# A change to a kernel

A Trainium2 kernel in raw Bass. Each change is traced through the code before it is run; then its result is given, and at the end why.

## The inputs

From the reference program:

~~~python
kernel_name = 'mk_conv_preact_d4_conv_nchw256_r2_007c32'
~~~

The reference program's inputs, by name, type and shape:

~~~text
x: float32 [2, 128, 48, 48]
L0_conv_pw_w: float32 [128, 128]
L0_conv_off_w: float32 [18, 128]
L0_conv_off_b: float32 [18]
L0_conv_dw_w: float32 [128, 3, 3]
L1_conv_w1: float32 [32, 128]
L1_conv_b1: float32 [32]
L1_conv_gamma: float32 [32]
L1_conv_beta: float32 [32]
L1_conv_w2: float32 [6272, 32]
L1_conv_b2: float32 [6272]
L2_conv_w_om: float32 [27, 128, 3, 3]
L2_conv_b_om: float32 [27]
L2_conv_w_dc: float32 [128, 128, 3, 3]
L2_conv_b_dc: float32 [128]
L3_conv_Wq: float32 [128, 128]
L3_conv_Wk: float32 [128, 128]
L3_conv_Wv: float32 [128, 128]
L3_conv_Wo: float32 [128, 128]
~~~

## The kernel

This version passes the check below. Parts that the changes do not touch are left out, as marked.

~~~python
from contextlib import ExitStack
import numpy as np
import concourse.bass as bass
from concourse import mybir
F32 = mybir.dt.float32
BF16 = mybir.dt.bfloat16
I32 = mybir.dt.int32
ALU = mybir.AluOpType
ACT = mybir.ActivationFunctionType
AX = mybir.AxisListType
B, C, H, W = 2, 128, 48, 48
S = H * W
N = B * S
GROUP = 4
ROWS = 8
CH = ROWS * W
NCH = S // CH
BANK = 512
K2 = 9
PW = 50
# ... lines 21 to 30 left out
RO = 32
# ... lines 32 to 39 left out
RP = 3 * RED
WQ = 4
HEADS, HD = 8, 16
NH = B * HEADS
KT = S // 128
QC = CH
# ... lines 46 to 57 stand in the diff
    def link(self, ins):
        self.count += 1
        ins.then_inc(self.sem, 1)
        self.eng.wait_ge(self.sem, self.base + self.count)
def semaphores(ctx, nc, prefix, names):
    return {n: ctx.enter_context(nc.semaphore(f"{prefix}_{n}")) for n in names.split()}
GN_SEMS = "stats means var std norm gchain "
def norm_vector(nc, dve, s, t, write, stats=None, loaded=None):
    chain = Chain(dve, s["gchain"])
# ... lines 67 to 75 left out
        last = nc.vector.bn_aggr(t["mv"][:, b, :], t["bst"][:, b, 0:stats, :].rearrange("p q e -> p (q e)"))
    chain.link(last)
    chain.link(nc.vector.tensor_tensor(t["msq"][:, :], t["mv"][:, :, 0], t["mv"][:, :, 0], ALU.mult))
    nc.vector.tensor_tensor(t["mv"][:, :, 1], t["mv"][:, :, 1], t["msq"][:, :], ALU.add).then_inc(s["stats"], 1)
# ... lines 80 to 89 left out
    nc.tensor.matmul(t["ps"][:, 0, 0:2 * B], t["gavg"][:, :], t["mv"][:, :, :].rearrange("p b e -> p (b e)"),
                     start=True, stop=True).then_inc(s["means"], 1)
# ... lines 92 to 94 left out
def window(img, b, r, ky, kx):
    at = (ROWS * r + ky) * PW + kx
# ... lines 97 to 100 left out
def sampling_layer(nc, g, modulated):
    TURNS = B * TILES // SLOTS
    with ExitStack() as ctx:
        def sb(name, shape, dt=F32):
            return ctx.enter_context(nc.sbuf_tensor(f"l{2 * modulated}_{name}", shape, dt))
        s = semaphores(ctx, nc, f"l{2 * modulated}", SAMPLE_SEMS)
        t = g
        ps = g["ps"]
# ... lines 109 to 127 left out
        else:
            wk = sb("wk", [128, K2, 128])
            offw, offb = g["off_w"], g["off_b"]
            xg = sb("xg", [128, N])
# ... lines 132 to 136 left out
        with nc.Block() as block:
# ... lines 138 to 146 left out
                        pool.sem_inc(s["passed"], 1)
# ... lines 148 to 252 left out
            def _(dve):
# ... lines 254 to 305 left out
                def sum_corners(turn, slot):
                    i = turn * SLOTS + slot
                    for gr in range(GROUPS):
                        dve.wait_ge(s["first_corner"], GROUPS * i + (gr + 1))
                        for j in range(1, 4):
                            for k in range(gr * GK, (gr + 1) * GK):
                                last = nc.vector.scalar_tensor_tensor(
# ... lines 313 to 408 left out
def involution_layer(nc, g):
    with ExitStack() as ctx:
        def sb(name, shape, dt=F32):
            return ctx.enter_context(nc.sbuf_tensor(f"l1_{name}", shape, dt))
        s = semaphores(ctx, nc, "l1", INV_SEMS)
        ps = g["ps"]
        xg = sb("xg", [128, N])
# ... lines 416 to 424 left out
        first = sb("first", [RP, 2, CH], BF16)
# ... lines 426 to 429 left out
        RING = K7
        ACC = 7
        PAIRS = B * NCH // 2
        TP, RW = 2 * TAPS, 2 * K7
# ... lines 434 to 449 left out
        with nc.Block() as block:
# ... lines 451 to 508 left out
            def _(dve):
# ... lines 510 to 541 left out
                def into_x(c):
                    xt = g["x"][:, bass.ds(c * CH, CH)]
                    nc.vector.tensor_tensor(xt, ps[:, ACC, 0:CH], xt, ALU.add).then_inc(s["added"], 1)
                STEPS = {2: (take_rest, 0), 5: (third_part, 0), 8: (take_rest, 1), 11: (third_part, 1)}
                def rows(pair, b, r2, first=False, last=False):
                    for row in range(RW):
                        half, ky = divmod(row, K7)
                        if row in STEPS and not last:
                            step, h = STEPS[row]
                            step(pair * 2 + (2 + h), h)
                        for kx in range(K7):
                            if kx == kind(row - 2)[2][0]:
                                dve.wait_ge(s["acc_mm"], pair * RW + (row + 1))
                            elif kx in ADDS_READING and not (first and row < 2):
                                dve.wait_ge(s["psum"], pair * pool_adds(RW) + (pool_adds(row - 2) + ADDS_READING[kx]))
                            dve.wait_ge(s["wgt_mm"], pair * TP + (row * K7 + kx + 1))
                            src = flat[:, bass.ds(b * IN + r2 * (2 * ROWS * IW) + (half * ROWS + ky) * IW,
                                                  ROWS * IW)] \
                                .rearrange("p (r w) -> p r w", w=IW)[:, :, kx:kx + W]
                            nc.vector.tensor_tensor(
                                prod[:, row % 2, kx, :].rearrange("p (r w) -> p r w", w=W),
                                ps[:, kx, 0:CH].rearrange("p (r w) -> p r w", w=W), src, ALU.mult) \
                                .then_inc(s["products"], 1)
                        if kind(row)[1]:
                            dve.wait_ge(s["products"], pair * TP + (row * K7 + K7 - 1 + RING))
                            nc.vector.tensor_tensor(prod[:, row % 2, 5, :], prod[:, row % 2, 5, :],
                                                    prod[:, row % 2, 4, :], ALU.add).then_inc(s["dsum"], 1)
                        if row == 1 and not first:
                            dve.wait_ge(s["acc_mm"], pair * RW + 2)
                            into_x(pair * 2 - 1)
                        if row == K7 + 1:
                            dve.wait_ge(s["acc_mm"], pair * RW + (K7 + 2))
                            into_x(pair * 2)
# ... lines 575 to 584 left out
            def _(pe):
# ... lines 586 to 595 left out
                def weights(pair, row, kx):
                    tap, k = row * K7 + kx, row * K7 % TAPS + kx
                    at = bass.ds(pair * (2 * CH) + (row // K7) * CH, CH)
# ... lines 599 to 603 left out
                def add(pair, row):
                    pe.wait_ge(s["psum"], pair * pool_adds(RW) + pool_adds(row + 1))
                    pe.wait_ge(s["dsum"], pair * vector_adds(RW) + vector_adds(row + 1))
                    pe.wait_ge(s["products"], pair * TP + ((row + 1) * K7 + RING))
# ... lines 608 to 614 left out
                def rows(pair, first):
                    pe.wait_ge(s["prepared"], pair * 2 + 2)
                    for row in range(RW):
                        for kx in range(K7):
                            weights(pair, row, kx)
                            if kx == ADD_AT and not (first and row < 2):
                                add(pair, row - 2)
                rows(0, True)
                with pe.Fori(1, PAIRS) as pair:
# ... lines 624 to 632 stand in the diff
            return ctx.enter_context(nc.sbuf_tensor(f"l3_{name}", shape, dt))
        s = semaphores(ctx, nc, "l3", ATT_SEMS)
        ps = g["ps"]
        xg = sb("xg", [128, N])
        part = sb("part", [128, B, 2, 3, S], BF16)
        rest = sb("rest", [128, 2, CH])
        v_all = sb("v_all", [128, NH, KT, HD])
        v_s = sb("v_s", [128, 2, KT, 32])
# ... lines 641 to 679 stand in the diff
        with nc.Block() as block:
            @block.sync
            def _(sp):
                def store(b):
                    for side in range(2):
                        sp.wait_ge(s["split"], (2 * b + side + 1) * NCH)
                        for p in range(3):
# ... lines 687 to 726 stand in the diff
            @block.gpsimd
            def _(pool):
                chain = Chain(pool, s["pchain"])
                chain.link(nc.gpsimd.memset(v_s[:, :, :, HD:32], 0.0))
                chain.link(nc.gpsimd.memset(ks[KROWS:KROWS + MROWS, :, :], 1.0))
                chain.link(nc.gpsimd.memset(o_s[:, :], 1.0))
                chain.link(nc.gpsimd.tensor_copy(identb[:, :], g["ident"][:, :]))
                nc.gpsimd.memset(v_s[:, :, :, HD:HD + 1], 1.0).then_inc(s["const"], 1)
                for b in range(B):
                    for side in range(2):
                        for r in range(NCH):
                            n = (2 * b + side) * NCH + r
                            pool.wait_ge(s["part2"], 2 * n + 2)
# ... lines 740 to 790 stand in the diff
                norm_scalar(nc, act, s, g)
                for b in range(B):
                    for side in range(2):
                        for r in range(NCH):
                            n = (2 * b + side) * NCH + r
                            act.wait_ge(s["proj"], n + 1)
# ... lines 797 to 847 stand in the diff
                    return nc.vector.tensor_scalar(xg[:, b * S:(b + 1) * S], g["x"][:, b * S:(b + 1) * S],
                                                   mean, rstd, ALU.subtract, ALU.mult)
                norm_vector(nc, dve, s, g, write, stats=TILES)
                for b in range(B):
                    for side in range(2):
                        for r in range(NCH):
                            n = (2 * b + side) * NCH + r
                            p0, p1 = (part[:, b, side, i, r * CH:(r + 1) * CH] for i in range(2))
                            dve.wait_ge(s["part1"], n + 1)
                            if n >= 2:
                                dve.wait_ge(s["split"], n - 1)
                            nc.vector.scalar_tensor_tensor(rest[:, n % 2, :], ps[:, n % 2, 0:CH],
                                                           HD ** -0.5 if side == 0 else 1.0, p0,
# ... lines 861 to 925 stand in the diff
                norm_tensor(nc, pe, s, g)
                for b in range(B):
                    pe.wait_ge(s["norm"], b + 1)
                    for side in range(2):
                        for r in range(NCH):
                            n = (2 * b + side) * NCH + r
                            if n >= 2:
                                pe.wait_ge(s["part2"], 2 * n - 3)
                            nc.tensor.matmul(ps[:, n % 2, 0:CH], g["wqk"][:, side, :],
                                             xg[:, b * S + r * CH:b * S + (r + 1) * CH],
# ... lines 936 to 1063 stand in the diff
    ("w1", [128, RP]), ("b1", [RP, 1]), ("gamma", [RP, 1]), ("beta", [RP, 1]),
    ("w2", [WQ * RED, TAPS * C // WQ]), ("b2", [TAPS, C]),
    ("w_om", [128, K2, RO]), ("b_om", [OT * RO, 1]), ("w_dc", [128, K2, 128]), ("b_dc", [128, 1]),
    ("wqk", [128, 2, 128]), ("wv", [128, 128]), ("wo", [128, 128]),
]
FIRST = 7
def load_first(sp, g):
    for b in range(B):
        sp.dma_start(g["x"][:, b * S:(b + 1) * S], g["in_x"][b, :, :]).then_inc(g["x_loaded"][b], 16)
    for name, shape in CONSTS[:FIRST]:
        sp.dma_start(g[name][:], g["consts"][name]).then_inc(g["first_loaded"], 16)
def load_rest(sp, g):
    for name, shape in CONSTS[FIRST:]:
        sp.dma_start(g[name][:], g["consts"][name]).then_inc(g["rest_loaded"], 16)
def split_weights(nc, dve, g):
    dve.wait_ge(g["rest_loaded"], 16 * (len(CONSTS) - FIRST))
    chain = Chain(dve, g["split"])
# ... lines 1081 to 1108 left out
        g["ps"] = ctx.enter_context(nc.psum_tensor("ps", [128, 8, BANK], F32))
# ... lines 1110 to 1127 left out
def lay_out(i):
# ... lines 1129 to 1131 left out
    base = np.stack([pos[:, :, None] // W - 1 + tap // 3, pos[:, :, None] % W - 1 + tap % 3], -1)
# ... lines 1133 to 1169 left out
~~~

## The check

Each version is built for the chip and then run in the instruction-level simulator with its race detector on. The run must end, and the outputs must be finite and agree with the reference within bounds. A version can fail by a data race, a semaphore race, a deadlock, NaN or inf, wrong values, a read of memory that it has not written, or a refusal by the build. The simulator fills memory that was never written with NaN and refuses most reads of bytes that still belong to an earlier tile. The race detector takes semaphore waits and drains, with what follows from them, as order. Queue order serves between TensorE's matmuls and transposes, except in the row-tile case below; on another engine it does not order a compute instruction's write after an earlier compute instruction's read, whatever the distance. It also counts as data races, when nothing orders them, two engines on one PSUM bank and 32-partition quadrant, reads included; two matmuls from different row tiles of one tiling mode into one bank and quadrant; and two Pool instructions in which different Q7 cores both read or both write the same 16 partitions, the cores being counted from each operand's start partition. A wait on an engine's compute instruction covers its earlier compute instructions. Most reads of SBUF or PSUM bytes last written under another tensor's name are refused, padding included.

## Change 1, to the kernel above

~~~diff
--- before.py
+++ after.py
@@ -46,12 +46,23 @@
 NQC = S // QC
 CHUNKS = NH * NQC
 CT = 4
-AHEAD = CT + 1
+BATCHES = CHUNKS // CT
+V_TILES = N // 128
+WPB = KT // 2
+WINDOWS = BATCHES * WPB
+WPC = 9
+WIDES = 4
+ALL_WIDES = CHUNKS * WPC
+LEAD = (CT + 1) * WPC
+ROWS_WARM = (14, 23, 32, 41)
+ROWS_AT = (0, 3, 5, 7)
+TURN_AT = 2
+Z_AT = (0, 1, 2, 3, 4, 5, 6, 7)
+ST_RING, AB, AB_RING, AV = 3, 3, 2, 7
 Q_PARTS = (0, 0, 0, 1, 1, 2)
 K_PARTS = (0, 1, 2, 0, 1, 0)
 KROWS = len(Q_PARTS) * HD
 MROWS = 3
-ERING = 3
 class Chain:
     def __init__(self, eng, sem):
         self.eng, self.sem, self.count, self.base = eng, sem, 0, 0
@@ -624,9 +635,39 @@
                     rows(pair, False)
                 add(PAIRS, -2)
                 add(PAIRS, -1)
-ATT_SEMS = GN_SEMS + ("const proj part1 part2 split v_mm v_all stored kmax0 kmax1 key0 key1 query0 query1 query2 "
-                      "v_slot st_mm exp av_mm a_mm max negmax nsplit rows_mm rows o_sb ot_mm ochain out z_in "
-                      "zt_mm zt z_mm z_added saved pchain passed")
+ATT_SEMS = GN_SEMS + ("const proj part1 part2 split stored kmax0 kmax1 key0 key1 query0 query1 query2 "
+                      "v_slot st_full st_free ab_full ab_free av_mm negmax nsplit o_sb ochain z_in "
+                      "saved pchain")
+class Entries:
+    def __init__(self):
+        self.st, self.ab = {}, {}
+        for n in range(LEAD):
+            self.ab["max", n] = len(self.ab)
+            if n < V_TILES:
+                self.st["value", n] = len(self.st)
+            if n in ROWS_WARM:
+                self.st["rows", ROWS_WARM.index(n)] = len(self.st)
+        for w in range(WINDOWS):
+            gb, at = divmod(w, WPB)
+            if at == TURN_AT and gb:
+                self.ab["turn", gb - 1] = len(self.ab)
+            if gb == BATCHES - 1 and at in Z_AT:
+                self.st["z", Z_AT.index(at)] = len(self.st)
+            for j in range(WIDES):
+                if wide_of(w, j) < ALL_WIDES:
+                    self.ab["max", wide_of(w, j)] = len(self.ab)
+                for i in (2 * j, 2 * j + 1):
+                    self.st["score", w, i] = len(self.st)
+            if gb == BATCHES - 1 and at in Z_AT:
+                self.ab["z", Z_AT.index(at)] = len(self.ab)
+            if at in ROWS_AT and gb < BATCHES - 1:
+                self.st["rows", (gb + 1) * CT + ROWS_AT.index(at)] = len(self.st)
+        self.ab["turn", BATCHES - 1] = len(self.ab)
+        for c in range(len(Z_AT), B * NCH):
+            self.st["z", c] = len(self.st)
+            self.ab["z", c] = len(self.ab)
+def wide_of(w, j):
+    return LEAD + WIDES * w + j
 def attention_layer(nc, g, out):
     with ExitStack() as ctx:
         def sb(name, shape, dt=F32):
@@ -641,39 +682,45 @@
         qs = sb("qs", [KROWS + MROWS, 3, CT * QC], BF16)
         ks = sb("ks", [KROWS + MROWS, 2, S], BF16)
         ka = sb("ka", [KROWS, 2, S], BF16)
-        e = sb("e", [128, ERING, CT, QC])
-        mx = sb("mx", [128, 2, 3, NQC])
+        e = sb("e", [128, 2, 2 * CT, QC])
+        mx = sb("mx", [128, 2, 3, 3])
         nm = sb("nm", [128, 2, 3])
         nr = sb("nr", [128, 2, 3])
         nsp = sb("nsp", [128, 2, 3, MROWS], BF16)
         identb = sb("identb", [128, 128], BF16)
         o_s = sb("o_s", [128, QC])
         rec = sb("rec", [128, 3, CT])
-        o_t = sb("o_t", [128, CT + CHUNKS, 3, HD])
         z_in = sb("z_in", [128, 2, 3, C])
         z_t = sb("z_t", [128, 2, CH])
+        o_t = xg[:, :].rearrange("p (g i d) -> p g i d", i=3, d=HD)
         stack = nc.dram_tensor("qk_parts", [2 * 3 * B * 128, S], BF16).ap()
-        ST, AB, AV, MISC = 0, 3, 6, 7
-        RING = 3
         kmax = [s["kmax0"], s["kmax1"]]
         key = [s["key0"], s["key1"]]
         query = [s["query0"], s["query1"], s["query2"]]
         KEY_LOADS = 16 * len(K_PARTS)
-        PIECES = [[(0, 0, 0, CT * QC)],
-                  [(0, CT * QC, 0, S - CT * QC), (1, 0, S - CT * QC, 2 * CT * QC - S)],
-                  [(1, 2 * CT * QC - S, 0, CT * QC)]]
-        BATCHES = len(PIECES)
-        PAIRS = NH // 2
-        UNITS = CT * KT
-        V_TILES = N // 128
-        ROWS_AT = (1, 6, 10, 15)
-        TURN_AT = 3
-        Z_AT = {5 + 2 * c: c for c in range(NCH)}
-        def z_banks(c):
-            return (AB if c < NCH else ST + c % 2), AB + 1 + c % 2
+        no = Entries()
+        def pieces(gb):
+            at = 0
+            while at < CT * QC:
+                head, q0 = divmod(gb * CT * QC + at, S)
+                n = min(CT * QC - at, S - q0)
+                yield head, q0, at, n
+                at += n
+        QUERY_LOADS = [16 * len(Q_PARTS) * len(list(pieces(gb))) for gb in range(BATCHES)]
+        def query_total(gb):
+            return sum(QUERY_LOADS[gb % 3:gb + 1:3])
+        def last_batch(head):
+            return ((head + 1) * NQC - 1) // CT
+        def last_chunk(c):
+            b, r = divmod(c, NCH)
+            return ((b + 1) * HEADS - 1) * NQC + r
+        def st_bank(n):
+            return n % ST_RING
+        def ab_bank(n):
+            return AB + 2 * (n % AB_RING)
         def gather_heads(engine, c):
             b, r = divmod(c, NCH)
-            g0 = CT + b * HEADS * NQC + r
+            g0 = b * HEADS * NQC + r
             return engine.tensor_copy(
                 z_in[:, c % 2, :, :].rearrange("p i (h d) -> p i h d", d=HD),
                 o_t[:, g0:g0 + (HEADS - 1) * NQC + 1:NQC, :, :].rearrange("p h i d -> p i h d"))
@@ -687,40 +734,40 @@
                             r0 = (side * 3 + p) * B * 128 + b * 128
                             sp.dma_start(stack[r0:r0 + 128, :], part[:, b, side, p, :]).then_inc(s["stored"], 16)
                     sp.wait_ge(s["stored"], 16 * 3 * 2 * (b + 1))
-                def keys(n, tile, slot, sem):
+                def keys(n, tile, sem):
                     for i, p in enumerate(K_PARTS):
-                        sp.dma_start(tile[HD * i:HD * (i + 1), slot, :],
-                                     stack[bass.ds(n * HD + (3 + p) * B * 128, HD), :]).then_inc(sem[slot], 16)
-                def queries(m, k):
-                    for head, q0, at, n in PIECES[k]:
+                        r0 = (3 + p) * B * 128 + n * HD
+                        sp.dma_start(tile[HD * i:HD * (i + 1), n % 2, :], stack[r0:r0 + HD, :]) \
+                            .then_inc(sem[n % 2], 16)
+                def queries(gb):
+                    for head, q0, at, n in pieces(gb):
                         for i, p in enumerate(Q_PARTS):
-                            sp.dma_start(qs[HD * i:HD * (i + 1), k, at:at + n],
-                                         stack[bass.ds(m * (2 * HD) + (head * HD + p * B * 128), HD), q0:q0 + n]) \
-                                .then_inc(query[k], 16)
+                            r0 = p * B * 128 + head * HD
+                            sp.dma_start(qs[HD * i:HD * (i + 1), gb % 3, at:at + n], stack[r0:r0 + HD, q0:q0 + n]) \
+                                .then_inc(query[gb % 3], 16)
                 store(0)
-                queries(0, 0)
-                keys(0, ka, 0, kmax)
-                queries(0, 1)
-                keys(0, ks, 0, key)
-                keys(1, ka, 1, kmax)
-                keys(1, ks, 1, key)
-                queries(0, 2)
+                queries(0)
+                keys(0, ka, kmax)
+                queries(1)
+                keys(0, ks, key)
+                keys(1, ka, kmax)
+                keys(1, ks, key)
+                queries(2)
                 store(1)
-                with sp.Fori(0, PAIRS - 1) as m:
-                    sp.wait_ge(s["a_mm"], m * (2 * NQC * KT) + NQC * KT)
-                    keys(m * 2 + 2, ka, 0, kmax)
-                    sp.wait_ge(s["st_mm"], m * (BATCHES * UNITS) + UNITS)
-                    queries(m + 1, 0)
-                    sp.wait_ge(s["a_mm"], m * (2 * NQC * KT) + 2 * NQC * KT)
-                    keys(m * 2 + 3, ka, 1, kmax)
-                    sp.wait_ge(s["st_mm"], m * (BATCHES * UNITS) + 2 * UNITS)
-                    keys(m * 2 + 2, ks, 0, key)
-                    queries(m + 1, 1)
-                    sp.wait_ge(s["st_mm"], m * (BATCHES * UNITS) + 3 * UNITS)
-                    queries(m + 1, 2)
-                    keys(m * 2 + 3, ks, 1, key)
+                for gb in range(BATCHES):
+                    for n in range(2, NH):
+                        if (NQC * (n - 1) * WPC - LEAD) // (WIDES * WPB) == gb - 1:
+                            sp.wait_ge(s["ab_full"], no.ab["max", NQC * (n - 1) * WPC - 1] + 1)
+                            keys(n, ka, kmax)
+                    if gb and gb + 2 < BATCHES:
+                        sp.wait_ge(s["st_full"], no.st["score", gb * WPB - 1, 2 * CT - 1] + 1)
+                        queries(gb + 2)
+                    for n in range(2, NH):
+                        if last_batch(n - 2) == gb - 1:
+                            sp.wait_ge(s["st_full"], no.st["score", gb * WPB - 1, 2 * CT - 1] + 1)
+                            keys(n, ks, key)
                 for c in range(B * NCH):
-                    sp.wait_ge(s["z_added"], c + 1)
+                    sp.wait_ge(s["ab_free"], no.ab["z", c] + 1)
                     b, r = divmod(c, NCH)
                     sp.dma_start(out[b, :, r * CH:(r + 1) * CH], g["x"][:, c * CH:(c + 1) * CH]).then_inc(s["saved"], 16)
                 sp.wait_ge(s["saved"], 16 * B * NCH)
@@ -740,51 +787,39 @@
                             nc.gpsimd.tensor_tensor(part[:, b, side, 2, r * CH:(r + 1) * CH], rest[:, n % 2, :],
                                                     part[:, b, side, 1, r * CH:(r + 1) * CH], ALU.subtract) \
                                 .then_inc(s["split"], 1)
-                def take_v(n, slot):
-                    nc.gpsimd.tensor_copy(
-                        v_s[:, slot, :, 0:HD],
-                        v_all[:, :, :, :].rearrange("p n t d -> p (n t d)")[:, bass.ds(n * (KT * HD), KT * HD)]
-                        .rearrange("p (t d) -> p t d", d=HD)).then_inc(s["v_slot"], 1)
-                def split_max(ga, slot):
+                pool.wait_ge(s["const"], 1)
+                def take_v(n):
+                    nc.gpsimd.tensor_copy(v_s[:, n % 2, :, 0:HD], v_all[:, n, :, :]).then_inc(s["v_slot"], 1)
+                def split_max(ga):
+                    slot = ga % 2
                     pool.wait_ge(s["negmax"], ga + 1)
-                    pool.sem_inc(s["passed"], 1)
+                    if ga >= 2:
+                        pool.wait_ge(s["st_full"], no.st["rows", ga - 2] + 1)
                     n1, n2, n3 = (nsp[:, slot, :, i] for i in range(3))
                     chain.link(nc.gpsimd.tensor_copy(n1, nm[:, slot, :]))
                     chain.link(nc.gpsimd.tensor_tensor(nr[:, slot, :], nm[:, slot, :], n1, ALU.subtract))
-                    pool.sem_inc(s["passed"], 1)
                     chain.link(nc.gpsimd.tensor_copy(n2, nr[:, slot, :]))
                     nc.gpsimd.tensor_tensor(n3, nr[:, slot, :], n2, ALU.subtract).then_inc(s["nsplit"], 1)
-                for ga in range(AHEAD):
-                    if ga >= 2:
-                        pool.wait_ge(s["rows_mm"], ga - 1)
-                    split_max(ga, ga % 2)
-                pool.wait_ge(s["v_all"], V_TILES)
-                pool.wait_ge(s["const"], 1)
-                pool.sem_inc(s["passed"], 1)
-                take_v(0, 0)
-                def pair(m, last):
-                    for k in range(BATCHES):
-                        if k == 0 or (k == 2 and not last):
-                            pool.wait_ge(s["av_mm"], m * (BATCHES * KT) + (k * KT + ERING))
-                            pool.sem_inc(s["passed"], 1)
-                            take_v(m * 2 + 1 + k // 2, 1 - k // 2)
-                        for i in range(CT):
-                            ahead = k * CT + i + AHEAD
-                            if not (last and ahead >= 2 * NQC):
-                                pool.wait_ge(s["rows_mm"], m * (2 * NQC) + (ahead - 1))
-                                split_max(m * (2 * NQC) + ahead, ahead % 2)
-                start = chain.count
-                with pool.Fori(0, PAIRS - 1) as m:
-                    chain.base = m * (3 * 2 * NQC)
-                    pair(m, False)
-                links = chain.count - start
-                assert links == 3 * 2 * NQC
-                chain.base, chain.count = 0, start + links * (PAIRS - 1)
-                pair(PAIRS - 1, True)
-                pool.wait_ge(s["out"], PAIRS * BATCHES // B + 2)
-                for c in range(NCH):
+                for ga in range(CT):
+                    split_max(ga)
+                pool.wait_ge(s["st_free"], no.st["value", V_TILES - 1] + 1)
+                take_v(0)
+                take_v(1)
+                split_max(CT)
+                for gb in range(BATCHES):
+                    for i in range(CT):
+                        ga = gb * CT + CT + 1 + i
+                        if ga < CHUNKS:
+                            split_max(ga)
+                        if i == 0:
+                            for n in range(2, NH):
+                                if last_batch(n - 2) == gb - 1:
+                                    pool.wait_ge(s["av_mm"], gb * WPB)
+                                    take_v(n)
+                for c in range(len(Z_AT)):
+                    pool.wait_ge(s["ab_free"], no.ab["turn", last_chunk(c) // CT] + 1)
                     if c >= 2:
-                        pool.wait_ge(s["zt_mm"], c - 1)
+                        pool.wait_ge(s["st_full"], no.st["z", c - 2] + 1)
                     gather_heads(nc.gpsimd, c).then_inc(s["z_in"], 1)
             @block.scalar
             def _(act):
@@ -797,51 +832,54 @@
                             nc.scalar.activation(part[:, b, side, 0, r * CH:(r + 1) * CH], ps[:, n % 2, 0:CH],
                                                  ACT.Copy, scale=HD ** -0.5 if side == 0 else 1.0) \
                                 .then_inc(s["part1"], 1)
-                def take_values(n):
+                act.wait_ge(s["const"], 1)
+                def take_value(n):
                     b, t = divmod(n, TILES)
-                    act.wait_ge(s["v_mm"], n + 1)
+                    at = no.st["value", n]
+                    act.wait_ge(s["st_full"], at + 1)
                     nc.scalar.copy(v_all[:, b * HEADS:(b + 1) * HEADS, t, :],
-                                   ps[:, ST + n % 2, 0:128].rearrange("p (h d) -> p h d", d=HD)) \
-                        .then_inc(s["v_all"], 1)
-                act.wait_ge(s["const"], 1)
-                act.sem_inc(s["exp"], RING)
-                def exp(step, kt, i):
-                    slot = kt % ERING
-                    act.wait_ge(s["st_mm"], step * CT + (i + 1))
-                    act.wait_ge(s["av_mm"], step + 1)
-                    nc.scalar.activation(e[:, slot, i, :], ps[:, ST + (kt * CT + i) % RING, 0:QC], ACT.Exp).then_inc(s["exp"], 1)
-                def rows(gr, slot, i):
-                    act.wait_ge(s["rows_mm"], gr + 1)
-                    nc.scalar.copy(qs[KROWS:KROWS + MROWS, slot, i * QC:(i + 1) * QC],
-                                   ps[KROWS:KROWS + MROWS, MISC, 0:QC]).then_inc(s["rows"], 1)
-                for ga in range(AHEAD):
-                    for n in range(ga * KT // 2, min((ga + 1) * KT // 2, V_TILES)):
-                        take_values(n)
-                    if ga:
-                        rows(ga - 1, 0, ga - 1)
-                for i in range(CT):
-                    exp(0, 0, i)
-                def pair(m, last):
-                    for k in range(BATCHES):
-                        gb = m * BATCHES + k
-                        end = last and k == BATCHES - 1
-                        for kt in range(KT):
-                            if not (end and kt == KT - 1):
-                                for i in range(CT):
-                                    exp(gb * KT + (kt + 1), kt + 1, i)
-                            if kt in ROWS_AT and not end:
-                                i = ROWS_AT.index(kt)
-                                rows(gb * CT + (CT + i), (k + 1) % BATCHES, i)
-                        act.wait_ge(s["av_mm"], gb * KT + (KT + ERING))
-                        act.wait_ge(s["ot_mm"], gb + 1)
-                        nc.scalar.copy(o_s[:, :], ps[:, AV, 0:QC]).then_inc(s["o_sb"], 1)
-                with act.Fori(0, PAIRS - 1) as m:
-                    pair(m, False)
-                pair(PAIRS - 1, True)
-                for c in range(NCH, B * NCH):
-                    act.wait_ge(s["zt_mm"], c + 1)
-                    act.wait_ge(s["z_mm"], c - 1)
-                    nc.scalar.copy(z_t[:, c % 2, :], ps[:, z_banks(c)[0], 0:CH]).then_inc(s["zt"], 1)
+                                   ps[:, st_bank(at), 0:128].rearrange("p (h d) -> p h d", d=HD)) \
+                        .then_inc(s["st_free"], 1)
+                def exp(w, i):
+                    at = no.st["score", w, i]
+                    act.wait_ge(s["st_full"], at + 1)
+                    if w >= 2:
+                        act.wait_ge(s["av_mm"], w - 1)
+                    nc.scalar.activation(e[:, w % 2, i, :], ps[:, st_bank(at), 0:QC], ACT.Exp).then_inc(s["st_free"], 1)
+                def take_rows(ga):
+                    at = no.st["rows", ga]
+                    act.wait_ge(s["st_full"], at + 1)
+                    nc.scalar.copy(qs[KROWS:KROWS + MROWS, ga // CT % 3, ga % CT * QC:(ga % CT + 1) * QC],
+                                   ps[KROWS:KROWS + MROWS, st_bank(at), 0:QC]).then_inc(s["st_free"], 1)
+                def take_sums(gb):
+                    act.wait_ge(s["av_mm"], (gb + 1) * WPB)
+                    if gb:
+                        act.wait_ge(s["ab_full"], no.ab["turn", gb - 1] + 1)
+                    nc.scalar.copy(o_s[:, :], ps[:, AV, 0:QC]).then_inc(s["o_sb"], 1)
+                def take_z(c):
+                    at = no.st["z", c]
+                    act.wait_ge(s["st_full"], at + 1)
+                    if c >= 2:
+                        act.wait_ge(s["ab_full"], no.ab["z", c - 2] + 1)
+                    nc.scalar.copy(z_t[:, c % 2, :], ps[:, st_bank(at), 0:CH]).then_inc(s["st_free"], 1)
+                for n in range(LEAD):
+                    if n < V_TILES:
+                        take_value(n)
+                    if n in ROWS_WARM:
+                        take_rows(ROWS_WARM.index(n))
+                for w in range(WINDOWS):
+                    gb, at = divmod(w, WPB)
+                    if gb == BATCHES - 1 and at in Z_AT:
+                        take_z(Z_AT.index(at))
+                    for i in range(2 * CT):
+                        exp(w, i)
+                    if at == 0 and gb:
+                        take_sums(gb - 1)
+                    if at in ROWS_AT and gb < BATCHES - 1:
+                        take_rows((gb + 1) * CT + ROWS_AT.index(at))
+                take_sums(BATCHES - 1)
+                for c in range(len(Z_AT), B * NCH):
+                    take_z(c)
             @block.vector
             def _(dve):
                 def write(b, mean, rstd):
@@ -861,65 +899,52 @@
                                                            ALU.mult, ALU.subtract).then_inc(s["part2"], 1)
                             dve.wait_ge(s["part2"], 2 * n + 1)
                             nc.vector.tensor_copy(p1, rest[:, n % 2, :]).then_inc(s["part2"], 1)
-                dve.sem_inc(s["max"], RING)
-                def reduce(ga, slot, u):
-                    dve.wait_ge(s["a_mm"], ga * KT + (u + 1))
-                    nc.vector.tensor_reduce(mx[:, slot, u // NQC, u % NQC:u % NQC + 1],
-                                            ps[:, AB + u % RING, 0:CH], AX.X, ALU.max).then_inc(s["max"], 1)
-                    if u == KT - 1:
-                        dve.wait_ge(s["max"], ga * KT + (KT + RING))
-                        nc.vector.tensor_reduce(nm[:, slot, :], mx[:, slot, :, :], AX.X, ALU.max, negate=True) \
+                def reduce(n):
+                    ga, u = divmod(n, WPC)
+                    at = no.ab["max", n]
+                    if u == 0 and ga >= 2:
+                        dve.wait_ge(s["nsplit"], ga - 1)
+                    dve.wait_ge(s["ab_full"], at + 1)
+                    nc.vector.tensor_reduce(mx[:, ga % 2, u // 3, u % 3:u % 3 + 1],
+                                            ps[:, ab_bank(at):ab_bank(at) + 2, 0:CH], AX.XY, ALU.max) \
+                        .then_inc(s["ab_free"], 1)
+                    if u == WPC - 1:
+                        dve.wait_ge(s["ab_free"], at + 1)
+                        nc.vector.tensor_reduce(nm[:, ga % 2, :], mx[:, ga % 2, :, :], AX.X, ALU.max, negate=True) \
                             .then_inc(s["negmax"], 1)
-                for ga in range(AHEAD):
-                    if ga >= 2:
-                        dve.wait_ge(s["nsplit"], ga - 1)
-                    for u in range(KT):
-                        reduce(ga, ga % 2, u)
-                def normalise(at):
-                    dve.wait_ge(s["ot_mm"], at + 1)
-                    sums = ps[:, MISC, 0:3 * 128].rearrange("p (t i d) -> p t i d", t=3, d=32)
+                def normalise(gb):
+                    at = no.ab["turn", gb]
+                    dve.wait_ge(s["ab_full"], at + 1)
+                    sums = ps[:, ab_bank(at), 0:3 * 128].rearrange("p (t i d) -> p t i d", t=3, d=32)
                     nc.vector.reciprocal(rec[:, :, :], sums[:, :, :, HD]).then_inc(s["ochain"], 1)
-                    dve.wait_ge(s["ochain"], at + 1)
-                    size = CT * 3 * HD
+                    dve.wait_ge(s["ochain"], gb + 1)
                     nc.vector.tensor_tensor(
-                        o_t[:, :, :, :].rearrange("p g t d -> p (g t d)")[:, bass.ds(at * size, size)]
-                        .rearrange("p (i t d) -> p t i d", t=3, d=HD),
+                        o_t[:, gb * CT:(gb + 1) * CT, :, :].rearrange("p i t d -> p t i d"),
                         sums[:, :, :, 0:HD], rec[:, :, :].unsqueeze(3).to_broadcast([128, 3, CT, HD]), ALU.mult) \
-                        .then_inc(s["out"], 1)
-                def pair(m, last):
-                    for k in range(BATCHES):
-                        for kt in range(KT):
-                            for i in range(CT):
-                                ahead, u = divmod(k * UNITS + kt * CT + i, KT)
-                                ahead += AHEAD
-                                if not (last and ahead >= 2 * NQC):
-                                    if u == 2:
-                                        dve.wait_ge(s["nsplit"], m * (2 * NQC) + (ahead - 1))
-                                    reduce(m * (2 * NQC) + ahead, ahead % 2, u)
-                                if kt == TURN_AT + 1 and i == 0:
-                                    normalise(m * BATCHES + k)
-                            if last and k == BATCHES - 1:
-                                if kt in Z_AT:
-                                    c = Z_AT[kt]
-                                    dve.wait_ge(s["zt_mm"], c + 1)
-                                    nc.vector.tensor_copy(z_t[:, c % 2, :], ps[:, z_banks(c)[0], 0:CH]) \
-                                        .then_inc(s["zt"], 1)
-                                if kt - 1 in Z_AT:
-                                    add_z(Z_AT[kt - 1])
+                        .then_inc(s["ab_free"], 1)
                 def add_z(c):
-                    dve.wait_ge(s["z_mm"], c + 1)
+                    at = no.ab["z", c]
+                    dve.wait_ge(s["ab_full"], at + 1)
                     xt = g["x"][:, c * CH:(c + 1) * CH]
-                    nc.vector.tensor_tensor(xt, ps[:, z_banks(c)[1], 0:CH], xt, ALU.add).then_inc(s["z_added"], 1)
-                with dve.Fori(0, PAIRS - 1) as m:
-                    pair(m, False)
-                pair(PAIRS - 1, True)
-                normalise(PAIRS * BATCHES)
-                dve.wait_ge(s["out"], PAIRS * BATCHES + 2)
-                for c in range(NCH, B * NCH + 2):
+                    nc.vector.tensor_tensor(xt, ps[:, ab_bank(at), 0:CH], xt, ALU.add).then_inc(s["ab_free"], 1)
+                for n in range(LEAD):
+                    reduce(n)
+                for w in range(WINDOWS):
+                    gb, at = divmod(w, WPB)
+                    if at == TURN_AT and gb:
+                        normalise(gb - 1)
+                    for j in range(WIDES):
+                        if wide_of(w, j) < ALL_WIDES:
+                            reduce(wide_of(w, j))
+                    if gb == BATCHES - 1 and at in Z_AT:
+                        add_z(Z_AT.index(at))
+                normalise(BATCHES - 1)
+                dve.wait_ge(s["ab_free"], no.ab["turn", BATCHES - 1] + 1)
+                for c in range(len(Z_AT), B * NCH + 2):
                     if c < B * NCH:
-                        dve.wait_ge(s["zt_mm"], c - 1)
+                        dve.wait_ge(s["st_full"], no.st["z", c - 2] + 1)
                         gather_heads(nc.vector, c).then_inc(s["z_in"], 1)
-                    if c >= NCH + 2:
+                    if c >= len(Z_AT) + 2:
                         add_z(c - 2)
             @block.tensor
             def _(pe):
@@ -936,128 +961,116 @@
                                              start=True, stop=True).then_inc(s["proj"], 1)
                 pe.wait_ge(s["part2"], 2 * 2 * B * NCH)
                 pe.wait_ge(s["const"], 1)
-                pe.sem_inc(s["av_mm"], ERING)
-                def scores(m, step, chunk, kt):
-                    i = chunk % CT
-                    if chunk % NQC == 0 and kt == 0:
-                        pe.wait_ge(key[chunk // NQC % 2], m * KEY_LOADS + (chunk // NQC // 2 + 1) * KEY_LOADS)
-                    pe.wait_ge(s["exp"], step * CT + (i + 1))
-                    nc.tensor.matmul(ps[:, ST + (kt * CT + i) % RING, 0:QC], ks[:, chunk // NQC % 2, kt * 128:(kt + 1) * 128],
-                                     qs[:, chunk // CT % BATCHES, i * QC:(i + 1) * QC], start=True, stop=True) \
-                        .then_inc(s["st_mm"], 1)
-                def by_query(m, chunk, u):
-                    if chunk % CT == 0 and u == 0:
-                        turn, slot = divmod(chunk // CT, BATCHES)
-                        loads = 16 * len(Q_PARTS) * len(PIECES[slot])
-                        pe.wait_ge(query[slot], m * loads + (turn + 1) * loads)
-                    if chunk % NQC == 0 and u == 0:
-                        pe.wait_ge(kmax[chunk // NQC % 2], m * KEY_LOADS + (chunk // NQC // 2 + 1) * KEY_LOADS)
-                    pe.wait_ge(s["max"], m * (2 * NQC * KT) + (chunk * KT + u + 1))
-                    q0 = chunk % CT * QC + (u // NQC) * 128
-                    nc.tensor.matmul(ps[:, AB + u % RING, 0:CH], qs[0:KROWS, chunk // CT % BATCHES, q0:q0 + 128],
-                                     ka[:, chunk // NQC % 2, (u % NQC) * CH:(u % NQC + 1) * CH],
-                                     start=True, stop=True).then_inc(s["a_mm"], 1)
-                def rows(gr, slot):
-                    pe.wait_ge(s["nsplit"], gr + 1)
+                def enter_st(at):
+                    if at >= ST_RING:
+                        pe.wait_ge(s["st_free"], at - ST_RING + 1)
+                    return st_bank(at)
+                def enter_ab(at):
+                    if at >= AB_RING:
+                        pe.wait_ge(s["ab_free"], at - AB_RING + 1)
+                    return ab_bank(at)
+                def score(w, i):
+                    gb, at = divmod(w, WPB)
+                    kt, j = 2 * at + i // CT, i % CT
+                    head, first = divmod(gb * CT + j, NQC)
+                    if i < CT and at == 0 and (first == 0 or j == 0):
+                        pe.wait_ge(key[head % 2], (head // 2 + 1) * KEY_LOADS)
+                    if i == 0 and at == 0:
+                        pe.wait_ge(s["st_free"], no.st["rows", gb * CT + CT - 1] + 1)
+                    bank = enter_st(no.st["score", w, i])
+                    nc.tensor.matmul(ps[:, bank, 0:QC], ks[:, head % 2, kt * 128:(kt + 1) * 128],
+                                     qs[:, gb % 3, j * QC:(j + 1) * QC], start=True, stop=True) \
+                        .then_inc(s["st_full"], 1)
+                def by_query(n):
+                    ga, u = divmod(n, WPC)
+                    head = ga // NQC
+                    if u == 0 and ga % CT == 0:
+                        pe.wait_ge(query[ga // CT % 3], query_total(ga // CT))
+                    if u == 0 and ga % NQC == 0:
+                        pe.wait_ge(kmax[head % 2], (head // 2 + 1) * KEY_LOADS)
+                    bank = enter_ab(no.ab["max", n])
+                    q0 = ga % CT * QC + u // 3 * 128
+                    for h in range(2):
+                        k0 = (u % 3 * 2 + h) * CH
+                        last = nc.tensor.matmul(ps[:, bank + h, 0:CH], qs[0:KROWS, ga // CT % 3, q0:q0 + 128],
+                                                ka[:, head % 2, k0:k0 + CH], start=True, stop=True)
+                    last.then_inc(s["ab_full"], 1)
+                def rows(ga):
+                    pe.wait_ge(s["nsplit"], ga + 1)
+                    bank = enter_st(no.st["rows", ga])
                     for i in range(3):
-                        last = nc.tensor.matmul(ps[KROWS:KROWS + MROWS, MISC, i * 128:(i + 1) * 128],
-                                                nsp[:, slot, i, :], identb[:, :], start=True, stop=True,
+                        last = nc.tensor.matmul(ps[KROWS:KROWS + MROWS, bank, i * 128:(i + 1) * 128],
+                                                nsp[:, ga % 2, i, :], identb[:, :], start=True, stop=True,
                                                 tile_position=(0, KROWS))
-                    last.then_inc(s["rows_mm"], 1)
+                    last.then_inc(s["st_full"], 1)
+                def weigh(w):
+                    gb, at = divmod(w, WPB)
+                    pe.wait_ge(s["st_free"], no.st["score", w, 2 * CT - 1] + 1)
+                    if at == 0:
+                        if gb:
+                            pe.wait_ge(s["o_sb"], gb)
+                        pe.wait_ge(s["v_slot"], (gb * CT + CT - 1) // NQC + 1)
+                    for h in range(2):
+                        for i in range(CT):
+                            last = nc.tensor.matmul(ps[32 * i:32 * i + 32, AV, 0:QC],
+                                                    v_s[:, (gb * CT + i) // NQC % 2, 2 * at + h, :],
+                                                    e[:, w % 2, h * CT + i, :],
+                                                    start=(at == 0 and h == 0), stop=(at == WPB - 1 and h == 1),
+                                                    tile_position=(0, 32 * i))
+                    last.then_inc(s["av_mm"], 1)
                 def turn_sums(gb):
+                    pe.wait_ge(s["o_sb"], gb + 1)
+                    bank = enter_ab(no.ab["turn", gb])
                     for i in range(3):
-                        last = nc.tensor.transpose(ps[:, MISC, i * 128:(i + 1) * 128], o_s[:, i * 128:(i + 1) * 128],
+                        last = nc.tensor.transpose(ps[:, bank, i * 128:(i + 1) * 128], o_s[:, i * 128:(i + 1) * 128],
                                                    g["ident"][:, :])
-                    last.then_inc(s["ot_mm"], 1)
-                def values(n):
-                    if n >= 2:
-                        pe.wait_ge(s["v_all"], n - 1)
-                    nc.tensor.matmul(ps[:, ST + n % 2, 0:128], xg[:, n * 128:(n + 1) * 128], g["wv"][:, :],
-                                     start=True, stop=True).then_inc(s["v_mm"], 1)
-                for ga in range(AHEAD):
-                    for u in range(KT):
-                        by_query(0, ga, u)
-                        if u % 2 and ga * KT + u < 2 * V_TILES:
-                            values((ga * KT + u) // 2)
-                    if ga:
-                        if ga >= 2:
-                            pe.wait_ge(s["rows"], ga - 1)
-                        rows(ga - 1, (ga - 1) % 2)
-                pe.wait_ge(s["rows"], CT)
-                pe.wait_ge(s["v_all"], V_TILES)
-                for i in range(CT):
-                    scores(0, 0, i, 0)
-                def pair(m, last):
-                    for k in range(BATCHES):
-                        gb = m * BATCHES + k
-                        end = last and k == BATCHES - 1
-                        if k < 2:
-                            pe.wait_ge(s["v_slot"], m * 2 + (k + 1))
-                        for kt in range(KT):
-                            if kt == KT - 1 and not end:
-                                pe.wait_ge(s["rows"], gb * CT + 2 * CT)
-                            for i in range(CT):
-                                ahead, u = divmod(k * UNITS + kt * CT + i, KT)
-                                if not (last and ahead + AHEAD >= 2 * NQC):
-                                    by_query(m, ahead + AHEAD, u)
-                                if kt + 1 < KT:
-                                    scores(m, gb * KT + (kt + 1), k * CT + i, kt + 1)
-                                elif not end:
-                                    scores(m, gb * KT + KT, (k + 1) * CT + i, 0)
-                            pe.wait_ge(s["exp"], gb * UNITS + (CT * (kt + 1) + RING))
-                            if kt == 0:
-                                pe.wait_ge(s["o_sb"], gb + 1)
-                            for i in range(CT):
-                                last_mm = nc.tensor.matmul(
-                                    ps[32 * i:32 * i + 32, AV, 0:QC], v_s[:, (k * CT + i) // NQC, kt, :],
-                                    e[:, kt % ERING, i, :],
-                                    start=(kt == 0), stop=(kt == KT - 1), tile_position=(0, 32 * i))
-                            last_mm.then_inc(s["av_mm"], 1)
-                            if kt in ROWS_AT and not end:
-                                i = ROWS_AT.index(kt)
-                                pe.wait_ge(s["rows"], gb * CT + (CT + i))
-                                pe.wait_ge(s["out"], gb + (kt > TURN_AT) + 1)
-                                rows(gb * CT + (CT + i), (CT + i) % 2)
-                            if kt == TURN_AT:
-                                if not end:
-                                    pe.wait_ge(s["rows"], gb * CT + (CT + 1))
-                                turn_sums(gb)
-                            if end:
-                                if kt - 1 in Z_AT:
-                                    project(Z_AT[kt - 1])
-                                if kt in Z_AT:
-                                    turn_heads(Z_AT[kt])
+                    last.then_inc(s["ab_full"], 1)
+                def value(n):
+                    bank = enter_st(no.st["value", n])
+                    nc.tensor.matmul(ps[:, bank, 0:128], xg[:, n * 128:(n + 1) * 128], g["wv"][:, :],
+                                     start=True, stop=True).then_inc(s["st_full"], 1)
                 def turn_heads(c):
                     pe.wait_ge(s["z_in"], c + 1)
-                    if c == 0:
-                        pe.wait_ge(s["max"], CHUNKS * KT + RING)
-                    elif c <= NCH:
-                        pe.wait_ge(s["zt"], c)
-                    else:
-                        pe.wait_ge(s["zt"], c - 1)
+                    bank = enter_st(no.st["z", c])
                     for i in range(3):
-                        last = nc.tensor.transpose(ps[:, z_banks(c)[0], i * 128:(i + 1) * 128], z_in[:, c % 2, i, :],
+                        last = nc.tensor.transpose(ps[:, bank, i * 128:(i + 1) * 128], z_in[:, c % 2, i, :],
                                                    g["ident"][:, :])
-                    last.then_inc(s["zt_mm"], 1)
+                    last.then_inc(s["st_full"], 1)
                 def project(c):
-                    pe.wait_ge(s["zt"], c + 1)
-                    if c >= 2:
-                        pe.wait_ge(s["z_added"], c - 1)
-                    nc.tensor.matmul(ps[:, z_banks(c)[1], 0:CH], g["wo"][:, :], z_t[:, c % 2, :],
-                                     start=True, stop=True).then_inc(s["z_mm"], 1)
-                pe.sem_inc(s["o_sb"], 1)
-                pe.sem_inc(s["out"], 1)
-                with pe.Fori(0, PAIRS - 1) as m:
-                    pair(m, False)
-                pair(PAIRS - 1, True)
-                pe.wait_ge(s["o_sb"], PAIRS * BATCHES + 1)
-                pe.wait_ge(s["out"], PAIRS * BATCHES + 1)
-                turn_sums(PAIRS * BATCHES)
-                turn_heads(NCH)
-                for c in range(NCH, B * NCH):
-                    if c + 1 < B * NCH:
-                        turn_heads(c + 1)
-                    project(c)
+                    pe.wait_ge(s["st_free"], no.st["z", c] + 1)
+                    bank = enter_ab(no.ab["z", c])
+                    nc.tensor.matmul(ps[:, bank, 0:CH], g["wo"][:, :], z_t[:, c % 2, :],
+                                     start=True, stop=True).then_inc(s["ab_full"], 1)
+                for n in range(LEAD):
+                    by_query(n)
+                    if n < V_TILES:
+                        value(n)
+                    if n in ROWS_WARM:
+                        rows(ROWS_WARM.index(n))
+                for w in range(WINDOWS):
+                    gb, at = divmod(w, WPB)
+                    if at == TURN_AT and gb:
+                        turn_sums(gb - 1)
+                    if gb == BATCHES - 1 and at in Z_AT:
+                        turn_heads(Z_AT.index(at))
+                    for j in range(WIDES):
+                        if wide_of(w, j) < ALL_WIDES:
+                            by_query(wide_of(w, j))
+                        score(w, 2 * j)
+                        score(w, 2 * j + 1)
+                    if gb == BATCHES - 1 and at in Z_AT:
+                        project(Z_AT.index(at))
+                    if w:
+                        weigh(w - 1)
+                    if at in ROWS_AT and gb < BATCHES - 1:
+                        rows((gb + 1) * CT + ROWS_AT.index(at))
+                weigh(WINDOWS - 1)
+                turn_sums(BATCHES - 1)
+                for c in range(len(Z_AT), B * NCH + 1):
+                    if c < B * NCH:
+                        turn_heads(c)
+                    if c > len(Z_AT):
+                        project(c - 1)
 CONSTS = [
     ("ident", [128, 128]), ("gavg", [128, 128]), ("base", [128, TILES * 2 * K2]),
     ("pw", [128, 128]), ("off_w", [128, 1, RO]), ("off_b", [OT * RO, 1]), ("dw", [128, K2]),
~~~

### Trace

1. Diff, in order.
 - Constants: BATCHES 24, WPB 9, WINDOWS 216, WPC 9, WIDES 4, ALL_WIDES 864, LEAD 45, V_TILES 36. PSUM: score ring in banks 0-2, wide ring in pairs 3-4 and 5-6, AV in 7. AHEAD and ERING go.
 - Semaphores: one full/free pair per ring replaces many names. `Entries` numbers the ring uses.
 - Buffers: `e` becomes [128,2,8,384], `mx` [128,2,3,3], `o_t` a view of `xg`.
 - SP: key and query loads, unrolled.
 - Pool: split_max, take_v and gathers; `passed` goes.
 - ACT: all st readers, and z copies.
 - DVE: two-bank reduces, normalise, add_z.
 - PE: windows of 4 wides and 8 scores, weigh one window late.

2. Do the numbers agree with issue order? PE warm-up: `by_query(n)`, `value(n)`, `rows`, as in `Entries`. PE window: turn (ab), heads (st), then per j a wide and two scores, project (ab), `rows` (st). `Entries` lists each ring in that order. ACT frees st as z, eight exps, rows. DVE frees ab as normalise, reduces, add_z. Each free semaphore has one incrementing engine, one count per entry. The tail's turn 23 and z 8 to 11 match too.

3. Can a bank be overwritten early? `enter_st(at)` waits `at - ST_RING + 1`: entry 3 waits st_free 1, the release of entry 0 in bank 0. `enter_ab` entry 2 waits ab_free 1 for banks 3-4. The first unguarded entries follow `part2` 48 = 2·24, so the projections in banks 0 and 1 have been read; DVE's part2 work follows ACT's `part1`. AV: `weigh` at at=0 waits `o_sb` gb, and take_sums waits av_mm (gb+1)·9. No two engines meet in a bank.

4. Wide reduce: u runs 0..8, query tile u//3, keys `(u % 3 * 2 + h) * CH`, 0 to 2304 complete. The input is [128,2,384] over two banks with `AX.XY`, output one column; the Trainium skill says one instruction may read several PSUM banks. All nine `mx` cells are written before the `nm` reduce, which waits ab_free at+1. Reuse of `mx` and `nm` for ga waits `nsplit` ga-1, so chunk ga-2 has been split.

5. Does `e` with two slots race? exp(w) waits av_mm w-1, meaning windows 0..w-2 are weighed. At w=2 that is weigh(0), issued at the end of PE window 1. weigh(w-1) waits the release of score(w-1,7). No cycle: PE issues all window-w scores before weigh(w-1), and exp(w) needs only weigh(w-2).

6. take_sums(gb-1) comes after the exps of w=9gb and waits av_mm 9gb, which weigh(9gb-1) raises in PE window 9gb. The next waiter on o_sb is weigh(9gb), in window 9gb+1. Overwriting `o_s` waits ab_full of turn gb-1. turn_sums runs at 9gb+2. Closed.

7. Could the lookahead deadlock through Pool? rows(4(g+1)+i) needs the wide 36g+44+9i, in window floor(9g-0.25+2.25i): g=1 gives 8, 11, 13, 15, against rows at 9, 12, 14, 16. split_max(ga) waits rows ga-2; split_max(13) waits rows(11) in window 16 while its last wide is 125 in window 20. take_v(2) in gb=2 waits av_mm 18, reached in window 18; rows(14) is due only in window 23. reduce(ga=16) in window 24 wants nsplit 15, after that. Warm-up: rows(0) at n=14 needs wide 8, rows(3) at 41 needs wide 35. No cycle.

8. `nsp`, `nr`: the chained n1 copy waits on Pool's own later count, which covers the preceding chunk's final subtract, so reusing `nr` is ordered; PE's read of `nsp` is covered by st_full rows ga-2. The removed `passed` increments have no printed waiter in attention.

9. SP. queries(gb+2) overwrites slot (gb-1)%3 after the last score of batch gb-1. queries(3) goes after window 8, needed at wide 108 in window 15. `ka`: n=2 goes at gb=1 after wide 53 (window 2), needed in window 15; n=3 waits wide 107 (window 15), needed at wide 162 in window 29; n=15 falls at gb=20. Each ka wait lies in batch gb-1, so it does not delay later loads past their need. `ks`: last_batch(0)=1, so n=2 after window 17, needed at chunk 12, window 27; n=15 at gb=21, needed in batch 22. PE waits the whole totals, and the next load on one semaphore is issued only after PE passed that wait. The Trainium skill warns about in-flight DMAs sharing a semaphore; here a same-slot successor is never in flight at the earlier wait.

10. `v_s`: weigh waits `(gb*CT+CT-1)//NQC + 1`: 1, 2, 2, 3 for gb 0..3. take_v(n) overwrites after av_mm gb·9 with last_batch(n-2)=gb-1. v_all is complete through st_free of value 35.

11. `qs` rows: take_rows of batch gb+1 writes slot (gb+1)%3; ACT already waited st_full for all scores of batch gb-2, the former reader. score at i=0, at=0 waits the release of rows gb·4+3.

12. `o_t` over `xg`: 4608 = 96·3·16, one tensor name. normalise(0) writes only after ab_full of turn 0, a PE instruction issued after all 36 `value` reads and the projections; so the write follows the reads. The `rec` rewrite: PE's turn waits ab_free of entries after the preceding normalise, and DVE waits that turn, so the old read is ordered, also for 22 to 23, where no wide remains.

13. Heads. last_chunk(0)=42, turn 10; last_chunk(6)=90, turn 22. turn 22 is normalised in window 209, turn_heads(6) is in 213. Chunks 92 to 95 need turn 23, waited by DVE itself. `z_in` is incremented by Pool eight times, then by DVE; does that race? DVE's first comes after ab_full turn 23, and PE issued turn 23 after turn_heads(7), which waited z_in 8. Ordered. Slot reuse waits st_full z c-2, `z_t` reuse waits ab_full z c-2. Gather's last index is 48+5+42=95, within 96.

14. Tail: PE heads 8, heads 9, project 8, heads 10; DVE gathers 8, 9, waits z 8, gathers 10, adds 8. No cycle. SP stores after ab_free of z c.

15. Space: `e` grows 6144 bytes per partition and `o_t` frees 19200. Operands stay legal: Pool reads no PSUM, and PSUM writes are only TensorE's.

16. Weighing: no fault was found. The riskiest new access is normalise's write into `xg`, closed by `dve.wait_ge(s["ab_full"], at + 1)` on a PE instruction behind all values. Residual doubt lies in names among the lines left out and in builder limits on the unrolled code. The forecast is that it passes.

Verdict before the run: it passes the check (chance of passing: 87 in 100).

### Result

The version passed the check. It also gave the right result on a Trainium2 chip.

## Why change 1 passed

A near version deadlocked:

~~~text
DeadlockException: Deadlock detected!
simulate(): machine quiescent with 5 timeline(s) still parked — deadlock:
  The program has branches, so an instruction said to be still to come may never run.
  Core 0: SP is stuck at I-7186 (DMACopy, kernel.py:772): l3_z_added (Sem236) is 0 and must be >= 1. Nothing found on this core adds to it.
  Core 0: DVE is stuck at I-25017 (EventSemaphore, just after kernel.py:929): barrier_Pool_Activation_PE_DVE_SP_release (Sem97) is 0 and must be >= 1. PL I-25022 (EventSemaphore) would add 4, but comes 1 instruction after I-25021, where PL is stuck.
[cut]
~~~

From that version to this one:

~~~diff
--- before.py
+++ after.py
@@ -638,5 +638,5 @@
 ATT_SEMS = GN_SEMS + ("const proj part1 part2 split stored kmax0 kmax1 key0 key1 query0 query1 query2 "
                       "v_slot st_full st_free ab_full ab_free av_mm negmax nsplit o_sb ochain z_in "
-                      "z_added saved pchain")
+                      "saved pchain")
 class Entries:
     def __init__(self):
@@ -768,5 +768,5 @@
                             keys(n, ks, key)
                 for c in range(B * NCH):
-                    sp.wait_ge(s["z_added"], c + 1)
+                    sp.wait_ge(s["ab_free"], no.ab["z", c] + 1)
                     b, r = divmod(c, NCH)
                     sp.dma_start(out[b, :, r * CH:(r + 1) * CH], g["x"][:, c * CH:(c + 1) * CH]).then_inc(s["saved"], 16)
~~~

The rule, from the code and the message: a semaphore wait ends only if some instruction raises that semaphore far enough. The change moves `add_z` off its private counter. It now ends in `ALU.add).then_inc(s["ab_free"], 1)`, so the store of a finished chunk of `g["x"]` must follow the same counter.

SP does so with `sp.wait_ge(s["ab_free"], no.ab["z", c] + 1)`. DVE alone raises `ab_free`, once per entry, in the order that `Entries` numbers: `normalise`, the reduces, `add_z`. The value therefore means that chunk c has been added, as well as every earlier entry.

The near version kept `sp.wait_ge(s["z_added"], c + 1)` and the name `z_added`, but no increment. Its message agrees: SP is stuck at a DMACopy, `l3_z_added` "is 0 and must be >= 1. Nothing found on this core adds to it". DVE is parked at a barrier release, the barrier's chain leading on to Pool. The two differing hunks remove the dead name and redirect the wait. Before change 1, the wait was fed by `.then_inc(s["z_added"], 1)`.

The rings also hold: `enter_st` and `enter_ab` wait for the release three and two entries back, and PE, ACT and DVE follow one numbering. This version passed on the simulator and gave the right result on a chip.

The trace in hindsight. Step 14's "SP stores after ab_free of z c" names the line that the near version lacked, and step 2 shows that the numbering behind it matches DVE's order. The trace treats that store in one clause and ranks `normalise` into `xg` as riskiest; of the removed names it follows only `passed` to its waiters.

Recounted and right: rows at windows 9, 12, 14, 16 against wides at 8, 11, 13, 15; wide 125 in window 20; key loads at batches 1, 2 and 20; gather index 95; 6144 and 19200 bytes.

The doubts in step 16 about left-out names and builder limits are settled by the pass. No step's finding rested on left-out lines.

To carry over. When a change folds private completion semaphores into a shared ring counter, list every remaining wait on each old name, stores on the DMA-issuing engine included, and check that an increment still feeds it and that the new count names the right entry.
